# A change to a kernel

A Trainium2 kernel in raw Bass. Each change is traced through the code before it is run; then its result is given, and at the end why.

## The inputs

From the reference program:

~~~python
kernel_name = 'mk_gps_d1_gnn_r8_ab5e6f'
~~~

The reference program's inputs, by name, type and shape:

~~~text
x: float32 [1250, 512]
src: int32 [40000]
dst: int32 [40000]
L0_gnn_W1: float32 [512, 256]
L0_gnn_b1: float32 [256]
L0_gnn_W2: float32 [256, 128]
L0_gnn_b2: float32 [128]
L0_gnn_W3: float32 [128, 128]
L0_gnn_b3: float32 [128]
L0_gnn_W4: float32 [512, 512]
L0_gnn_b4: float32 [512]
L0_mix_base_centers: float32 [8, 16, 64]
L0_mix_center_deltas: float32 [8, 16, 64]
L0_mix_log_scales: float32 [8, 16]
L0_mix_log_amps: float32 [8, 16]
L0_mix_movement_scale_param: float32 [1]
L0_mix_temperature: float32 [1]
L0_mix_qkv_w: float32 [1536, 512]
L0_mix_out_w: float32 [512, 512]
L0_ffn_Wg: float32 [512, 8]
L0_ffn_W1: float32 [8, 512, 256]
L0_ffn_b1: float32 [8, 256]
L0_ffn_W2: float32 [8, 256, 512]
L0_ffn_b2: float32 [8, 512]
L0_ffn_ln_g: float32 [512]
L0_ffn_ln_b: float32 [512]
L0_ffn_out_g: float32 [512]
L0_ffn_out_b: float32 [512]
~~~

## The kernel

This version passes the check below. Parts that the changes do not touch are left out, as marked.

~~~python
from contextlib import ExitStack
import concourse.bass as bass
from concourse import mybir
ALU = mybir.AluOpType
ACT = mybir.ActivationFunctionType
AX = mybir.AxisListType
F32 = mybir.dt.float32
F32R = mybir.dt.float32r
F16 = mybir.dt.float16
I32 = mybir.dt.int32
R = 125
DUO = 2
ROUND = 12582912.0
def tools(nc, ctx, phase):
    def sb(name, shape, dtype=F32):
        return ctx.enter_context(nc.sbuf_tensor(f"{phase}_{name}", shape, dtype))
    def banks(name, count):
        return ctx.enter_context(nc.psum_tensor(f"{phase}_{name}", [128, count, 512], F32))
    def sem(name):
        return ctx.enter_context(nc.semaphore(f"{phase}_{name}"))
    return sb, banks, sem
# ... lines 22 to 31 left out
def adjacency(nc, src, dst, ident, zero_hot, adj, dinv):
    n_nodes = adj.shape[2]
    tiles = n_nodes // R
    groups = src.shape[0] // (DUO * R)
# ... lines 36 to 38 left out
    with ExitStack() as ctx:
        sb, banks, sem = tools(nc, ctx, "adjacency")
# ... lines 41 to 64 left out
        rows = sb("rows", [R, 3, n_nodes])
        degree = sb("degree", [R, tiles])
        root = sb("root", [R, tiles])
        ps = banks("ps", 8)
# ... lines 69 to 99 left out
        def _(pool):
# ... lines 101 to 108 left out
            for b in range(tiles):
                own = rows[:, b % 3, b * R:(b + 1) * R]
                pool.wait_ge(counts_out, b + 1)
                nc.gpsimd.tensor_tensor(own, own, ident[0:R, 0:R], ALU.add).then_inc(loops_in, 1)
        @block.vector
        def _(dve):
# ... lines 115 to 127 left out
            link(nc.vector.tensor_scalar(first_less[:, :, :], group_col[:, :, :], -float(groups), None, ALU.add))
            link(nc.vector.tensor_scalar(last_less[:, :, :], group_col[:, :, :], -1.0, -1.0, ALU.mult, ALU.add))
            link(nc.vector.tensor_scalar(low_end[:, :], low[:, :], -float(R - 1), None, ALU.add))
# ... lines 131 to 136 left out
            for n, col in enumerate((src_col, dst_col)):
# ... lines 138 to 146 left out
            link(nc.vector.tensor_scalar(bounds_f[:, 0:tiles], ps[0:1, 1, 0:tiles], float(groups), float(groups - 1), ALU.add, ALU.min))
            link(nc.vector.tensor_scalar(span_f[:, 0, :], ps[0:1, 1, tiles:2 * tiles], -1.0, None, ALU.mult))
            link(nc.vector.tensor_tensor(span_f[:, 1, :], span_f[:, 0, :], bounds_f[:, 0:tiles], ALU.subtract))
            link(nc.vector.tensor_scalar(span_f[:, 2, :], span_f[:, 1, :], 1.0 / visits, 0.5 - 0.5 / visits, ALU.mult, ALU.add))
            link(nc.vector.tensor_scalar(span_f[:, 3, :], span_f[:, 2, :], ROUND, None, ALU.add))
            link(nc.vector.tensor_scalar(bounds_f[:, tiles:2 * tiles], span_f[:, 3, :], -ROUND, 1.0, ALU.add, ALU.max))
# ... lines 153 to 156 left out
            for b in range(tiles):
# ... lines 158 to 171 left out
                if b >= 1:
                    dve.wait_ge(root_ready, b)
                    nc.vector.reciprocal(dinv[:, b - 1:b], root[:, b - 1:b]).then_inc(dinv_ready, 1)
            dve.wait_ge(root_ready, tiles)
            nc.vector.reciprocal(dinv[:, tiles - 1:tiles], root[:, tiles - 1:tiles]).then_inc(dinv_ready, 1)
        @block.scalar
        def _(act):
            def scale_rows(b):
                act.wait_ge(loops_in, b + 1)
                act.wait_ge(dinv_ready, b + 1)
                nc.scalar.mul(rows[:, b % 3, :], rows[:, b % 3, :], dinv[:, b:b + 1]).then_inc(rows_scaled, 1)
            def blocks_out(b):
                for n, (t0, t1) in enumerate(turn_groups):
# ... lines 185 to 187 left out
            for b in range(tiles):
# ... lines 189 to 193 left out
                nc.scalar.activation(rows[:, b % 3, :].rearrange("p (c n) -> p c n", n=part), count_rows(b),
# ... lines 195 to 203 left out
        def _(pe):
            pe.wait_ge(edge_f, 2)
            for n, edges in enumerate((src_f, dst_f)):
                for q in range(2 * DUO):
                    last = nc.tensor.transpose(ps[0:R, 2 + n, q * rows_in:(q + 1) * rows_in], edges[:, q * R:(q + 1) * R],
                                               ident[0:rows_in, 0:rows_in])
                last.then_inc(edge_turned, 1)
            pe.wait_ge(cand_ready, 2)
            for g in range(2):
                last = nc.tensor.transpose(ps[0:2 * tiles, 0, g * rows_in:(g + 1) * rows_in], candidates[:, g, :],
                                           ident[0:rows_in, 0:rows_in])
            last.then_inc(cand_turned, 1)
            pe.wait_ge(extreme_ready, 1)
            nc.tensor.transpose(ps[0:1, 1, 0:2 * tiles], extreme[:, :], ident[0:2 * tiles, 0:2 * tiles]).then_inc(extreme_turned, 1)
# ... lines 218 to 220 left out
            def turn(b):
                pe.wait_ge(rows_scaled, b + 1)
                for n, (t0, t1) in enumerate(turn_groups):
                    g = 3 * b + n
                    if g >= 2:
                        pe.wait_ge(block_out, g - 1)
                    for t in range(t0, t1):
                        last = nc.tensor.transpose(ps[0:R, 6 + (b + n) % 2, (t - t0) * R:(t - t0 + 1) * R],
                                                   rows[:, b % 3, t * R:(t + 1) * R], ident[0:R, 0:R])
                    last.then_inc(block_turned, 1)
            before = 0
            for b in range(tiles):
                if b >= 2:
                    pe.wait_ge(counts_out, b - 1)
                    turn(b - 2)
                rounds = pe.value_load(bounds[0:1, tiles + b:tiles + b + 1], min_val=1, max_val=groups // visits + 1)
                first = 3 * (b % 2)
                for c, width in enumerate((512, 512, 256)):
# ... lines 239 to 253 left out
            turn(tiles - 2)
            turn(tiles - 1)
def turn_normalised(nc, name, x_tiles, ident, turned_hi, turned_lo, eps, gain=None, offset=None):
    tiles = x_tiles.shape[1]
    width = x_tiles.shape[2]
    blocks = width // 128
    with ExitStack() as ctx:
        sb, banks, sem = tools(nc, ctx, name)
# ... lines 262 to 269 left out
        ps = banks("ps", 2)
# ... lines 271 to 277 left out
        hi_ready = sem("hi_ready")
        lo_ready = sem("lo_ready")
# ... lines 280 to 285 left out
        def _(sp):
            for n, row in enumerate((gain, offset)):
# ... lines 288 to 294 left out
        def _(dve):
            for t in range(tiles):
                if t >= 2:
                    dve.wait_ge(moments_ready, t - 1)
                nc.vector.bn_stats(stats[:, t % 2, :], x_tiles[:, t, :]).then_inc(stats_ready, 1)
# ... lines 300 to 302 left out
            nc.vector.reciprocal(scale[:, :], root[:, :]).then_inc(scale_ready, 1)
            dve.wait_ge(scale_ready, 1)
            for t in range(tiles + 1):
                if t < tiles:
                    if t >= 2:
                        dve.wait_ge(turned, t - 1)
                    nc.vector.tensor_scalar(unit[:, t % 2, :], x_tiles[:, t, :], moments[:, t, 0:1], scale[:, t:t + 1],
                                            ALU.subtract, ALU.mult).then_inc(unit_ready, 1)
                if t >= 1:
                    n = t - 1
                    at = slice(n * R, (n + 1) * R)
                    dve.wait_ge(hi_ready, n + 1)
                    whole = turned_view(n) if gain is None else affine[:, n % 2, :].rearrange("p (k n) -> p k n", n=R)
                    nc.vector.tensor_tensor(turned_lo[:, :, at], whole, turned_hi[:, :, at].bitcast(F32),
                                            ALU.subtract).then_inc(lo_ready, 1)
        @block.scalar
        def _(act):
# ... lines 320 to 322 left out
            for t in range(tiles):
                act.wait_ge(turned, t + 1)
                whole = turned_view(t)
                if gain is not None:
                    act.wait_ge(gains_in, 32)
                    if t >= 2:
                        act.wait_ge(lo_ready, t - 1)
# ... lines 330 to 335 left out
                nc.scalar.copy(turned_hi[:, :, t * R:(t + 1) * R], whole).then_inc(hi_ready, 1)
        @block.tensor
        def _(pe):
            for t in range(tiles):
                pe.wait_ge(unit_ready, t + 1)
                if t >= 2:
                    pe.wait_ge(lo_ready, t - 1)
                for k in range(blocks):
                    last = nc.tensor.transpose(turned_view(t)[:, k, :], unit[:, t % 2, k * 128:(k + 1) * 128],
                                               ident[0:R, 0:R])
# ... lines 346 to 348 left out
def graph_layers(nc, turned_hi, turned_lo, adj, dinv, weights, biases, kept):
    n_nodes = adj.shape[2]
    tiles = n_nodes // R
    chunks = spans(n_nodes, 500)
    sizes = [tuple(w.shape) for w in weights]
    with ExitStack() as ctx:
        sb, banks, sem = tools(nc, ctx, "graph")
# ... lines 356 to 362 left out
        ps = banks("ps", 8)
# ... lines 364 to 373 left out
        def _(sp):
# ... lines 375 to 378 left out
            for b in biases:
                m = b.shape[0] // 128
# ... lines 381 to 384 left out
        def _(dve):
# ... lines 386 to 388 left out
            nc.vector.tensor_tensor(w1_lo[:, :, :], w1[:, :, :], w1_hi[:, :, :].bitcast(F32), ALU.subtract).then_inc(w1_part, 1)
# ... lines 390 to 400 left out
        def _(act):
            act.wait_ge(w_in, 16 * 5)
            done = 0
            for n in range(3):
                _, _, _, out_blocks, first = layers[n]
                for m in range(out_blocks):
                    act.wait_ge(gathered, done + 1)
                    for c, (a, b) in enumerate(chunks):
                        nc.scalar.activation(kept[:, first + m, a:b], ps[:, 3 * (done % 2) + c, 0:b - a], ACT.Relu,
# ... lines 410 to 412 left out
        def _(pe):
            pe.wait_ge(w1_part, 2)
            pe.wait_ge(w_in, 16 * 5)
            rows = 0
            done = 0
            for n in range(3):
                w, depth, source, out_blocks, first = layers[n]
# ... lines 420 to 422 left out
                for t in range(tiles):
                    if rows >= 2:
                        pe.wait_ge(rows_out, rows - 1)
                    to = ps[0:R, 6 + t % 2, 0:wide]
                    at = slice(t * R, (t + 1) * R)
                    for k in range(depth):
                        if n:
                            last = nc.tensor.matmul(to, kept[:, source + k, at], w[:, k, :],
                                                    start=(k == 0), stop=(k == depth - 1))
                        else:
                            nc.tensor.matmul(to, turned_hi[:, k, at], w1_hi[:, k, :], start=(k == 0), stop=False)
                            nc.tensor.matmul(to, turned_hi[:, k, at], w1_lo[:, k, :], start=False, stop=False)
                            last = nc.tensor.matmul(to, turned_lo[:, k, at], w1_hi[:, k, :],
                                                    start=False, stop=(k == depth - 1))
                    last.then_inc(rows_done, 1)
                    rows += 1
                for m in range(out_blocks):
                    if done >= 2:
                        pe.wait_ge(kept_ready, len(chunks) * (done - 1))
                    for t in range(tiles):
                        if m == 0:
                            pe.wait_ge(rows_out, rows - tiles + t + 1)
                        for c, (a, b) in enumerate(chunks):
# ... lines 446 to 450 left out
CODES = 64
def splat_constants(nc, a, ident, center_hi, center_lo, columns, part_mask, head_sum, inv_temp):
    heads, splats, depth = a["base_centers"].shape
    pairs = heads // 2
    with ExitStack() as ctx:
        sb, banks, sem = tools(nc, ctx, "splats")
# ... lines 457 to 480 left out
        ps = banks("ps", 2)
# ... lines 482 to 491 left out
        def _(pool):
# ... lines 493 to 499 left out
            for h in range(2):
# ... lines 501 to 504 left out
                last = nc.gpsimd.memset(head_sum[depth * h:depth * (h + 1), at:at + 3 * splats].bitcast(F32), 1.0)
            last.then_inc(cleared, 1)
        @block.sync
        def _(sp):
            sp.wait_ge(cleared, 1)
            for h in range(2):
                for r in range(3):
                    rows = slice(CODES * h + splats * r, CODES * h + splats * (r + 1))
                    own = slice(depth * h, depth * (h + 1))
                    for to, name in ((base, "base_centers"), (delta, "center_deltas")):
                        sp.dma_start(to[rows, :, own], a[name].rearrange("(p h) s d -> h s p d", h=2)[h]).then_inc(loaded, 16)
                    for to, name in ((log_scale, "log_scales"), (log_amp, "log_amps")):
                        sp.dma_start(to[rows, :], a[name].rearrange("(p h) s -> h s p", h=2)[h],
                                     allow_slow_non_contiguous=True).then_inc(loaded, 16)
            sp.dma_start(move[:, :], a["movement_scale_param"].partition_broadcast(128)).then_inc(loaded, 16)
            sp.dma_start(temp[:, :], a["temperature"].partition_broadcast(R)).then_inc(loaded, 16)
# ... lines 521 to 530 left out
        def _(dve):
# ... lines 532 to 538 left out
            link(nc.vector.tensor_scalar(move_one[:, :], move_exp[:, :], 1.0, None, ALU.add))
            link(nc.vector.reciprocal(move_rec[:, :], move_one[:, :]))
            link(nc.vector.tensor_scalar(move_by[:, :], move_rec[:, :], 0.1, None, ALU.mult))
            link(nc.vector.scalar_tensor_tensor(out=centers[:, :, :], in0=delta[:, :, :], scalar=move_by[:, 0:1],
                                                in1=base[:, :, :], op0=ALU.mult, op1=ALU.add))
            nc.vector.tensor_copy(center_f[:, :, :], centers[:, :, :]).then_inc(centers_ready, 1)
            link(nc.vector.tensor_tensor(squares[:, :, :], centers[:, :, :], centers[:, :, :], ALU.mult))
            link(nc.vector.tensor_reduce(center_sq[:, :], squares[:, :, :], AX.X, ALU.add))
            link(nc.vector.tensor_scalar(clipped[:, :], scales[:, :], 0.0001, 2.0, ALU.max, ALU.min))
            link(nc.vector.tensor_tensor(scale_sq[:, :], clipped[:, :], clipped[:, :], ALU.mult))
            link(nc.vector.tensor_scalar(var_eps[:, :], scale_sq[:, :], 1e-8, None, ALU.add))
            link(nc.vector.reciprocal(inv_var[:, :], var_eps[:, :]))
# ... lines 551 to 559 left out
            link(nc.vector.reciprocal(inv_temp[:, :], temp_max[:, :]))
            dve.wait_ge(halved, 1)
            nc.vector.tensor_tensor(center_lo[:, :, :], center_f[:, :, :], center_hi[:, :, :].bitcast(F32), ALU.subtract)
        @block.tensor
        def _(pe):
            pe.wait_ge(cleared, 2)
            for n in range(3):
                last = nc.tensor.matmul(ps[:, 1, n:n + 1], mask_rows[:, n, :], ident[0:1, 0:1], start=True, stop=True)
            last.then_inc(masks_turned, 1)
            pe.wait_ge(centers_ready, 1)
            for p in range(pairs):
                last = nc.tensor.transpose(ps[:, 0, p * 128:(p + 1) * 128], center_f[:, p, :], ident[:, :])
            last.then_inc(centers_turned, 1)
def attention(nc, a, ident, x_hi, x_lo, attended):
    n_nodes = x_hi.shape[2]
    tiles = n_nodes // R
    pairs = a["base_centers"].shape[0] // 2
    splats = a["base_centers"].shape[1]
    depth = a["base_centers"].shape[2]
    features = x_hi.shape[1] * 128
    blocks = x_hi.shape[1]
    wide = attended.shape[2]
# ... lines 582 to 589 left out
    maxima = [("max", m) for m in range(3 * tiles)] + [("turn", 0)]
# ... lines 591 to 594 left out
    def side_steps(more):
        number = 0
        plan = []
        for h in range(2):
            left = list(prepare) if h == 0 and more else []
            for n in range(slots):
# ... lines 601 to 606 left out
                for _ in range(0 if n < 3 else 2 if n in doubled else 1):
                    if left:
                        steps.append(left.pop(0))
                plan.append([(number + i, kind, index) for i, (kind, index) in enumerate(steps)])
# ... lines 611 to 614 left out
    with ExitStack() as ctx:
        sb, banks, sem = tools(nc, ctx, "attention")
# ... lines 617 to 622 left out
        splat_constants(nc, a, ident, center_hi, center_lo, columns, part_mask, head_sum, inv_temp)
# ... lines 624 to 627 left out
        w_hi = sb("w_hi", [128, 3, blocks, 128], F32R)
        w_lo = sb("w_lo", [128, 3, blocks, 128], F32R)
# ... lines 630 to 641 left out
        v_hi = sb("v_hi", [R, tiles, 2, depth + 1], F32R)
        v_lo = sb("v_lo", [R, tiles, 2, depth + 1], F32R)
        v_next_hi = sb("v_next_hi", [R, tiles, 2, depth], F32R)
        v_next_lo = sb("v_next_lo", [R, tiles, 2, depth], F32R)
# ... lines 646 to 653 left out
        mixed = sb("mixed", [depth + 1, 2, 2 * quarter])
        ps = banks("ps", 8)
# ... lines 656 to 668 left out
        def pair_of_banks(first, rows):
            return ps[0:rows, first:first + 2, 0:quarter]
        def turned_v(at_bank, g):
            t0, t1 = v_groups[g]
            return ps[0:R, at_bank, 0:(t1 - t0) * 128].rearrange("p (t h d) -> p t h d", h=2, d=depth)
# ... lines 674 to 676 left out
        def _(sp):
# ... lines 678 to 685 left out
            def store(p, h, half):
                sp.wait_ge(s["mixed_out"], p * 4 + 2 * h + half + 2)
                sp.dma_start(attended[bass.ds(p * 2 + h, 1), :, 2 * quarter * half:2 * quarter * (half + 1)].rearrange("a d n -> (a d) n"),
# ... lines 689 to 706 left out
        def _(pool):
# ... lines 708 to 717 left out
            def head_v(h):
                nc.gpsimd.tensor_copy(v_hi[:, :, h, 0:depth], v_next_hi[:, :, h, :].bitcast(F32))
                nc.gpsimd.tensor_copy(v_lo[:, :, h, 0:depth], v_next_lo[:, :, h, :].bitcast(F32)).then_inc(s["v_in"], 1)
# ... lines 721 to 735 left out
        def _(dve):
            def write_q(n, h):
                rows = slice(CODES * h, CODES * (h + 1))
                dve.wait_ge(s["weights_parted"], n * 6 + 3)
                nc.vector.scalar_tensor_tensor(out=q_stack[rows, h, 0:n_nodes], in0=weight_hi[rows, 0, :].bitcast(F32),
                                               scalar=part_mask[rows, 0:1], in1=weight_amp[rows, 0, :],
                                               op0=ALU.mult, op1=ALU.add).then_inc(s["q_in"], 1)
# ... lines 743 to 745 left out
            def side(step, first, n, head, in_loop, started):
# ... lines 747 to 753 left out
                if kind == "w":
                    nc.vector.tensor_tensor(w_lo[:, i, :, :], turned_w(held), w_hi[:, i, :, :].bitcast(F32), ALU.subtract).then_inc(s["side_free"], 1)
                elif kind in ("q", "k"):
                    at = n * 6 + (0 if kind == "q" else 3) + i
                    nc.vector.tensor_tensor(side_lo[:, a0:a1], ps[:, held, 0:a1 - a0], side_hi[:, a0:a1].bitcast(F32), ALU.subtract).then_inc(s["side_free"], 1)
                    nc.vector.tensor_copy(square_hi[:, a0:a1], square[:, i % 2, 0:a1 - a0]).then_inc(s["squares_parted"], 1)
                    dve.wait_ge(s["squares_parted"], at + 1)
                    nc.vector.tensor_tensor(square_lo[:, a0:a1], square[:, i % 2, 0:a1 - a0], square_hi[:, a0:a1].bitcast(F32),
                                            ALU.subtract).then_inc(s["squares_ready"], 1)
                elif kind in ("q_dist", "k_dist"):
# ... lines 764 to 770 left out
                    if m == 1:
# ... lines 772 to 774 left out
                        nc.vector.scalar_tensor_tensor(out=k_next[:, a0:a1], in0=weight_hi[:, 1, a0:a1].bitcast(F32),
                                                       scalar=part_mask[:, 1:2], in1=weight_amp[:, 1, a0:a1],
                                                       op0=ALU.mult, op1=ALU.add).then_inc(s["k_next_in"], 1)
                elif kind == "v":
                    nc.vector.tensor_copy(v_rows[:, a0:a1], ps[:, held, 0:a1 - a0]).then_inc(s["side_free"], 1)
                elif kind == "v_turn":
                    t0, t1 = v_groups[i]
                    nc.vector.tensor_tensor(v_next_lo[:, t0:t1, :, :], turned_v(held, i), v_next_hi[:, t0:t1, :, :].bitcast(F32),
                                            ALU.subtract).then_inc(s["side_free"], 1)
                elif kind == "max":
                    t, c = divmod(i, 3)
# ... lines 786 to 791 left out
                elif kind == "turn":
# ... lines 793 to 799 left out
                    nc.vector.tensor_tensor(shift_lo[:, :], shift[:, :], shift_hi[:, :].bitcast(F32), ALU.subtract).then_inc(s["shift_parted"], 1)
            def one_pair(p, more):
                for h in range(2):
                    for n in range(slots):
# ... lines 804 to 810 left out
                        nc.vector.tensor_tensor(prob_lo[:, n % 3, :], prob[:, n % 2, :], prob_hi[:, n % 3, :].bitcast(F32),
                                                ALU.subtract).then_inc(s["prob_lo_ready"], 1)
# ... lines 813 to 819 left out
            for number, (kind, i) in enumerate(opening):
# ... lines 821 to 828 left out
        def _(act):
            def side(step, first, n, in_loop, started):
# ... lines 831 to 836 left out
                if kind == "w":
                    nc.scalar.copy(w_hi[:, i, :, :], turned_w(held)).then_inc(s["side_scaled"], 1)
# ... lines 839 to 853 left out
            def mix_out(p, h, half):
                act.wait_ge(s["mix_step"], (p * 2 + h) * slots + (half + 1) * tiles)
                act.wait_ge(stored[half], (p * 2 + h + 1) * 16)
                nc.scalar.copy(mixed[:, half, :].rearrange("p (a n) -> p a n", a=2), pair_of_banks(6, depth + 1)).then_inc(s["mixed_out"], 1)
# ... lines 858 to 879 left out
            for number, (kind, i) in enumerate(opening):
# ... lines 881 to 885 left out
        def _(pe):
            def side(step, first, n, head, h, in_loop):
# ... lines 888 to 893 left out
                if kind == "w":
                    pe.wait_ge(s["raw_in"], n * 48 + 48)
                    for k in range(blocks):
                        last = nc.tensor.transpose(turned_w(held)[:, k, :], raw[:, i, k * 128:(k + 1) * 128], ident[:, :])
                elif kind in ("q", "k", "v"):
                    m = "qkv".index(kind)
                    for k in range(blocks):
                        for x in (x_hi, x_lo):
                            nc.tensor.matmul(to, w_hi[:, m, k, :], x[:, k, a0:a1], start=(k == 0 and x is x_hi), stop=False)
                        last = nc.tensor.matmul(to, w_lo[:, m, k, :], x_hi[:, k, a0:a1], start=False, stop=(k == blocks - 1))
                elif kind in ("q_dist", "k_dist"):
                    pe.wait_ge(s["own_in"], n + 1)
                    pe.wait_ge(s["squares_ready"], n * 6 + (1 if kind == "q_dist" else 4) + i)
                    products = ((own_hi, side_hi), (own_lo, side_hi), (own_hi, side_lo), (head_sum, square_hi), (head_sum, square_lo))
                    for m, (w, x) in enumerate(products):
                        last = nc.tensor.matmul(to, w[:, :], x[:, a0:a1], start=(m == 0), stop=(m == 4))
                elif kind == "v_turn":
                    t0, t1 = v_groups[i]
                    for t in range(t0, t1):
                        last = nc.tensor.transpose(ps[0:R, held, (t - t0) * 128:(t - t0 + 1) * 128], v_rows[:, t * R:(t + 1) * R], ident[:, :])
                elif kind == "max":
                    t, c = divmod(i, 3)
# ... lines 916 to 922 left out
                elif kind == "turn":
                    pe.wait_ge(s["max_ready"], head + 1)
                    last = nc.tensor.transpose(ps[0:tiles, held, 0:R], row_max[:, :], ident[0:R, 0:R])
# ... lines 926 to 928 left out
            def one_pair(p, more):
                def mix(h, n):
                    half, t = divmod(n, tiles)
# ... lines 932 to 937 left out
                    for m, (v, prb) in enumerate(((v_hi, prob_hi), (v_lo, prob_hi), (v_hi, prob_lo))):
                        if m == 2:
                            pe.wait_ge(s["prob_lo_ready"], at + 1)
                        for c in range(2):
                            last = nc.tensor.matmul(ps[0:depth + 1, 6 + c, 0:quarter], v[:, t, h, :],
                                                    prb[:, n % 3, c * quarter:(c + 1) * quarter],
                                                    start=(t == 0 and m == 0), stop=(t == tiles - 1 and m == 2),
                                                    skip_group_check=True)
                    last.then_inc(s["mix_step"], 1)
                for h in range(2):
                    head = p * 2 + h
                    pe.wait_ge(s["k_in"], p + 1)
                    pe.wait_ge(s["shift_in"], head * 32 + 32)
                    def logits(n):
                        half, t = divmod(n, tiles)
                        if n >= 2 or h == 1:
                            pe.wait_ge(s["prob_ready"], head * slots + n - 1)
                        for c in range(2):
                            at = (2 * half + c) * quarter
                            last = nc.tensor.matmul(ps[0:R, 2 + 2 * (n % 2) + c, 0:quarter], k_stack[:, t * R:(t + 1) * R],
                                                    q_stack[:, h, at:at + quarter], start=True, stop=True)
                        last.then_inc(s["logits_ready"], 1)
                    logits(0)
                    if h == 1:
                        mix(0, slots - 1)
                    for n in range(slots):
                        if n + 1 < slots:
                            logits(n + 1)
                        if n >= 1:
                            mix(h, n - 1)
                        for step in head_steps(h, more)[n]:
                            side(step, first_number(p), p + 1, head + 1, 1 - h, True)
                mix(1, slots - 1)
            pe.wait_ge(s["ready"], 4)
            for number, (kind, i) in enumerate(opening):
                side((number, kind, i), 0, 0, 0, 0, False)
# ... lines 974 to 984 stand in the diff
        w_hi = sb("w_hi", [128, 2, blocks, width], F32R)
        w_lo = sb("w_lo", [128, 2, blocks, width], F32R)
        offset = sb("offset", [R, width])
        heads = sb("heads", [128, 2, n_nodes])
# ... lines 989 to 1002 stand in the diff
                    sp.wait_ge(s["raw_turned"], n - 1)
                sp.dma_start(raw[:, n % 2, :], w[n % blocks * 128:(n % blocks + 1) * 128, :]).then_inc(raw_in[n % 2], 16)
# ... lines 1005 to 1079 stand in the diff
        sb, banks, sem = tools(nc, ctx, name)
        stats = sb("stats", [R, 2, 6])
        moments = sb("moments", [R, tiles, 2])
        root = sb("root", [R, tiles])
        scale = sb("scale", [R, tiles])
        eps_col = sb("eps_col", [R, 1])
        rows = sb("rows", [R, 2, width])
        names = "eps_in rows_in stats_ready moments_ready root_ready scale_ready unit_ready gained shifted finished stored"
        s = {n: sem(n) for n in names.split()}
        block = ctx.enter_context(nc.Block())
        @block.sync
        def _(sp):
            if gain is not None:
                sp.dma_start(rows[:, 0, :], gain.partition_broadcast(R)).then_inc(s["rows_in"], 16)
                sp.dma_start(rows[:, 1, :], offset.partition_broadcast(R)).then_inc(s["rows_in"], 16)
                for t in range(tiles):
                    sp.wait_ge(s["finished"], t + 1)
                    sp.dma_start(out[t * R:(t + 1) * R, :], x_tiles[:, t, :]).then_inc(s["stored"], 16)
                sp.wait_ge(s["stored"], 16 * tiles)
        @block.gpsimd
        def _(pool):
            nc.gpsimd.memset(eps_col[:, :], eps).then_inc(s["eps_in"], 1)
            if gain is not None:
                pool.wait_ge(s["rows_in"], 32)
                for t in range(tiles):
                    pool.wait_ge(s["gained"], t + 1)
                    nc.gpsimd.tensor_tensor(x_tiles[:, t, :], out_tiles[:, t, :], rows[:, 1, :], ALU.add).then_inc(s["shifted"], 1)
        @block.vector
        def _(dve):
            for t in range(tiles):
                if t >= 2:
                    dve.wait_ge(s["moments_ready"], t - 1)
                nc.vector.bn_stats(stats[:, t % 2, :], x_tiles[:, t, :]).then_inc(s["stats_ready"], 1)
                dve.wait_ge(s["stats_ready"], t + 1)
                nc.vector.bn_aggr(moments[:, t, :], stats[:, t % 2, :]).then_inc(s["moments_ready"], 1)
            dve.wait_ge(s["root_ready"], 1)
            nc.vector.reciprocal(scale[:, :], root[:, :]).then_inc(s["scale_ready"], 1)
            dve.wait_ge(s["scale_ready"], 1)
            for t in range(tiles):
                nc.vector.tensor_scalar(out_tiles[:, t, :], x_tiles[:, t, :], moments[:, t, 0:1], scale[:, t:t + 1],
                                        ALU.subtract, ALU.mult).then_inc(s["unit_ready"], 1)
                if gain is not None:
                    dve.wait_ge(s["rows_in"], 32)
                    dve.wait_ge(s["unit_ready"], t + 1)
                    nc.vector.tensor_tensor(out_tiles[:, t, :], out_tiles[:, t, :], rows[:, 0, :], ALU.mult).then_inc(s["gained"], 1)
                    if t >= 1:
                        dve.wait_ge(s["shifted"], t)
                        nc.vector.tensor_tensor(x_tiles[:, t - 1, :], x_tiles[:, t - 1, :], residual[:, t - 1, :], ALU.add).then_inc(s["finished"], 1)
            if gain is not None:
                dve.wait_ge(s["shifted"], tiles)
                nc.vector.tensor_tensor(x_tiles[:, tiles - 1, :], x_tiles[:, tiles - 1, :], residual[:, tiles - 1, :], ALU.add).then_inc(s["finished"], 1)
# ... lines 1131 to 1135 left out
def gate(nc, x_hi, x_lo, w_gate, b2, ident, unit, share, mixed):
    tiles, experts = share.shape[1], share.shape[2]
    width = b2.shape[1]
    blocks = w_gate.shape[0] // 128
    with ExitStack() as ctx:
        sb, banks, sem = tools(nc, ctx, "gate")
        w = sb("w", [128, blocks, experts])
        w_hi = sb("w_hi", [128, blocks, experts], F32R)
        w_lo = sb("w_lo", [128, blocks, experts], F32R)
# ... lines 1145 to 1150 left out
        total = sb("total", [R, tiles])
# ... lines 1152 to 1162 left out
        ps = banks("ps", 5)
# ... lines 1164 to 1179 left out
        def _(dve):
# ... lines 1181 to 1188 left out
            link(nc.vector.tensor_copy(w_hi[:, :, :], w[:, :, :]))
            nc.vector.tensor_tensor(w_lo[:, :, :], w[:, :, :], w_hi[:, :, :].bitcast(F32), ALU.subtract).then_inc(s["parted"], 1)
# ... lines 1191 to 1193 left out
            nc.vector.tensor_tensor(less[:, :, :], logit[:, :, :], along(top_logit[:, :]), ALU.subtract).then_inc(s["less_ready"], 1)
            dve.wait_ge(s["exp_ready"], 1)
            link(nc.vector.tensor_reduce(total[:, :], exps[:, :, :], AX.X, ALU.add))
            link(nc.vector.reciprocal(total_rec[:, :], total[:, :]))
# ... lines 1198 to 1205 left out
            link(nc.vector.tensor_tensor(pair_sum[:, :], best[:, :, 0], best[:, :, 1], ALU.add))
            link(nc.vector.reciprocal(pair_rec[:, :], pair_sum[:, :]))
# ... lines 1208 to 1212 left out
            nc.vector.tensor_tensor(share[:, :, :], weighed[:, 0, :, :], weighed[:, 1, :, :], ALU.add).then_inc(s["shared"], 1)
# ... lines 1214 to 1217 left out
            for t in range(tiles):
                dve.wait_ge(s["biased"], t + 1)
                nc.vector.tensor_tensor(mixed[:, t, :], ps[0:R, 3 + t % 2, :], unit[:, t, :], ALU.add).then_inc(s["bias_out"], 1)
        @block.tensor
        def _(pe):
            pe.wait_ge(s["parted"], 1)
            for t in range(tiles):
                at = slice(t * R, (t + 1) * R)
                for k in range(blocks):
                    for m, (left, right) in enumerate(((x_hi, w_hi), (x_hi, w_lo), (x_lo, w_hi))):
                        last = nc.tensor.matmul(ps[0:R, 0, t * experts:(t + 1) * experts], left[:, k, at], right[:, k, :],
# ... lines 1229 to 1231 left out
            for t in range(tiles):
                if t == 8:
                    pe.wait_ge(s["turn_out"], 1)
                last = nc.tensor.transpose(ps[0:experts, 1 + t // 4 % 2, t % 4 * R:(t % 4 + 1) * R], share[:, t, :], ident[0:R, 0:R])
# ... lines 1236 to 1243 left out
def experts_mix(nc, x_hi, x_lo, w1, b1, w2, share, mixed):
    tiles = mixed.shape[1]
    n_nodes = x_hi.shape[2]
    experts, width, hidden = w1.shape
    k1, k2 = width // 128, hidden // 128
    chunks = spans(n_nodes, 500)
    with ExitStack() as ctx:
        sb, banks, sem = tools(nc, ctx, "experts")
# ... lines 1252 to 1261 left out
        ps = banks("ps", 8)
# ... lines 1263 to 1280 left out
        def _(dve):
            def split_w1(e):
# ... lines 1283 to 1285 left out
                nc.vector.tensor_tensor(w1_lo[:, :, :], raw1[:, :, :], w1_hi[:, :, :].bitcast(F32), ALU.subtract).then_inc(s["w1_lo_ready"], 1)
            def expert(e, last):
# ... lines 1288 to 1290 left out
                nc.vector.tensor_tensor(w2_lo[:, :, :], raw2[:, :, :], w2_hi[:, :, :].bitcast(F32), ALU.subtract).then_inc(s["w2_lo_ready"], 1)
                for m in range(k2):
                    for c, (a, b) in enumerate(chunks):
# ... lines 1294 to 1297 left out
                        nc.vector.tensor_tensor(act_lo[:, m, a:b], act_f[:, m, a:b], act_hi[:, m, a:b].bitcast(F32), ALU.subtract).then_inc(s["act_lo_ready"], 1)
                if not last:
                    split_w1(e + 1)
                for t in range(tiles):
                    dve.wait_ge(s["output"], e * tiles + (t + 1))
                    nc.vector.scalar_tensor_tensor(out=mixed[:, t, :], in0=ps[0:R, 6 + t % 2, :],
                                                   scalar=share[:, t, e:e + 1] if last else share[:, t, bass.ds(e, 1)],
                                                   in1=mixed[:, t, :], op0=ALU.mult, op1=ALU.add).then_inc(s["added"], 1)
# ... lines 1306 to 1312 left out
        def _(act):
            act.sem_inc(s["act_lo_ready"], parts)
            with act.Fori(0, experts) as e:
                act.wait_ge(s["bias_in"], e * 16 + 16)
                for m in range(k2):
                    for c, (a, b) in enumerate(chunks):
# ... lines 1319 to 1324 left out
        def _(pe):
            with pe.Fori(0, experts) as e:
                pe.wait_ge(s["w1_lo_ready"], e + 2)
                for m in range(k2):
                    for c, (a, b) in enumerate(chunks):
                        n = m * len(chunks) + c
                        pe.wait_ge(s["act_ready"], e * parts + (n + 1))
                        for k in range(k1):
                            for i, (w, x) in enumerate(((w1_hi, x_hi), (w1_hi, x_lo), (w1_lo, x_hi))):
                                last = nc.tensor.matmul(ps[:, n, 0:b - a], w[:, k, m * 128:(m + 1) * 128], x[:, k, a:b],
                                                        start=(k == 0 and i == 0), stop=(k == k1 - 1 and i == 2))
                        last.then_inc(s["projected"], 1)
                pe.wait_ge(s["w2_lo_ready"], e + 2)
                for t in range(tiles):
                    at = slice(t * R, (t + 1) * R)
                    chunk = [c for c, (a, b) in enumerate(chunks) if a <= t * R < b][0]
                    pe.wait_ge(s["act_lo_ready"], e * parts + (parts + (k2 - 1) * len(chunks) + chunk + 1))
                    pe.wait_ge(s["added"], e * tiles + (tiles + t - 1))
                    for k in range(k2):
                        for i, (h, w) in enumerate(((act_hi, w2_hi), (act_hi, w2_lo), (act_lo, w2_hi))):
                            last = nc.tensor.matmul(ps[0:R, 6 + t % 2, :], h[:, k, at], w[:, k, :],
                                                    start=(k == 0 and i == 0), stop=(k == k2 - 1 and i == 2))
                    last.then_inc(s["output"], 1)
def constants(nc, ident, zero_hot, x, x_tiles):
    with ExitStack() as ctx:
        sb, banks, sem = tools(nc, ctx, "constants")
        zeroed = sem("zeroed")
        x_in = sem("x_in")
        block = ctx.enter_context(nc.Block())
        @block.sync
        def _(sp):
            sp.dma_start(x_tiles[:, :, :], x.rearrange("(t p) n -> p t n", p=R)).then_inc(x_in, 16)
            sp.wait_ge(x_in, 16)
        @block.gpsimd
        def _(pool):
            nc.gpsimd.memset(ident[:, :], 0.0).then_inc(zeroed, 1)
            nc.gpsimd.memset(zero_hot[:, :], 0.0)
            pool.wait_ge(zeroed, 1)
            nc.gpsimd.affine_select(out=ident[:, :], in_=ident[:, :], compare_op=ALU.not_equal, fill=1.0,
                                    base=0, pattern=[[-1, 128]], channel_multiplier=1)
def graph_transformer(nc, a, out):
    n_nodes, width = a["x"].shape
    tiles = n_nodes // R
    blocks = width // 128
    heads, _, depth = a["L0_mix_base_centers"].shape
    experts = a["L0_ffn_W1"].shape[0]
# ... lines 1371 to 1376 stand in the diff
        with ExitStack() as first:
            sb, banks, sem = tools(nc, first, "mixers")
            kept = sb("kept", [128, blocks, n_nodes])
            with ExitStack() as own:
                sb, banks, sem = tools(nc, own, "inputs")
                x_hi = sb("x_hi", [128, blocks, n_nodes], F32R)
                x_lo = sb("x_lo", [128, blocks, n_nodes], F32R)
                with ExitStack() as graph:
                    sb, banks, sem = tools(nc, graph, "edges")
                    zero_hot = sb("zero_hot", [R, 512], F16)
                    x_tiles = sb("x_tiles", [R, tiles, width])
                    adj = sb("adj", [R, tiles, n_nodes])
                    dinv = sb("dinv", [R, tiles])
                    constants(nc, ident, zero_hot, a["x"], x_tiles)
                    turn_normalised(nc, "norm1", x_tiles, ident, x_hi, x_lo, eps)
                    adjacency(nc, a["src"], a["dst"], ident, zero_hot, adj, dinv)
                    graph_layers(nc, x_hi, x_lo, adj, dinv, [a[f"L0_gnn_W{n}"] for n in (1, 2, 3)],
                                 [a[f"L0_gnn_b{n}"] for n in (1, 2, 3)], kept)
                attention(nc, {k[len("L0_mix_"):]: v for k, v in a.items() if k.startswith("L0_mix_")}, ident, x_hi, x_lo, attended)
# ... lines 1396 to 1402 stand in the diff
            share = sb("share", [R, tiles, experts])
            f_hi = sb("f_hi", [128, blocks, n_nodes], F32R)
            f_lo = sb("f_lo", [128, blocks, n_nodes], F32R)
            normalise(nc, "norm2", x_new, unit, eps)
            turn_normalised(nc, "norm3", unit, ident, f_hi, f_lo, eps, a["L0_ffn_ln_g"], a["L0_ffn_ln_b"])
            gate(nc, f_hi, f_lo, a["L0_ffn_Wg"], a["L0_ffn_b2"], ident, unit, share, mixed)
            experts_mix(nc, f_hi, f_lo, a["L0_ffn_W1"], a["L0_ffn_b1"], a["L0_ffn_W2"], share, mixed)
            normalise(nc, "norm4", mixed, unit, eps, a["L0_ffn_out_g"], a["L0_ffn_out_b"], x_new, out)
INPUTS = (["x", "src", "dst"] + [f"L0_gnn_{w}{n}" for n in (1, 2, 3, 4) for w in "Wb"]
          + ["L0_mix_" + n for n in ("base_centers", "center_deltas", "log_scales", "log_amps", "movement_scale_param",
                                     "temperature", "qkv_w", "out_w")]
          + ["L0_ffn_" + n for n in ("Wg", "W1", "b1", "W2", "b2", "ln_g", "ln_b", "out_g", "out_b")])
def kernel(**inputs):
    import numpy as np
    import concourse.bacc as bacc
    from concourse.bass_utils import run_bass_kernel_spmd as run
    nc = bacc.Bacc("TRN2", target_bir_lowering=False, num_devices=1)
    arrays = {f"in_{name}": np.ascontiguousarray(inputs[name]) for name in INPUTS}
    args = {name[3:]: nc.dram_tensor(name, v.shape, mybir.dt.from_np(v.dtype), kind="ExternalInput").ap()
            for name, v in arrays.items()}
    out = nc.dram_tensor("out_0", inputs["x"].shape, F32, kind="ExternalOutput").ap()
    graph_transformer(nc, args, out)
    return run(nc, [arrays], core_ids=[0]).results[0]["out_0"]
~~~

## The check

Each version is built for the chip and then run in the instruction-level simulator with its race detector on. The run must end, and the outputs must be finite and agree with the reference within bounds. A version can fail by a data race, a semaphore race, a deadlock, NaN or inf, wrong values, a read of memory that it has not written, or a refusal by the build. The simulator fills memory that was never written with NaN and refuses most reads of bytes that still belong to an earlier tile. The race detector takes semaphore waits and drains, with what follows from them, as order. Queue order serves between TensorE's matmuls and transposes, except in the row-tile case below; on another engine it does not order a compute instruction's write after an earlier compute instruction's read, whatever the distance. It also counts as data races, when nothing orders them, two engines on one PSUM bank and 32-partition quadrant, reads included; two matmuls from different row tiles of one tiling mode into one bank and quadrant; and two Pool instructions in which different Q7 cores both read or both write the same 16 partitions, the cores being counted from each operand's start partition. A wait on an engine's compute instruction covers its earlier compute instructions. Most reads of SBUF or PSUM bytes last written under another tensor's name are refused, padding included.

## Change 1, to the kernel above

~~~diff
--- before.py
+++ after.py
@@ -974,11 +974,13 @@
             with pe.Fori(0, pairs - 1) as p:
                 one_pair(p, True)
             one_pair(pairs - 1, False)
-def combine(nc, x, attended, graph_w, graph_b, out_w, ident, kept, x_tiles):
+def combine(nc, x, attended, inverses, graph_w, graph_b, out_w, ident, kept, x_tiles):
     tiles, width = x_tiles.shape[1], x_tiles.shape[2]
     n_nodes = kept.shape[2]
     blocks = width // 128
     depth = attended.shape[1] - 1
+    heads_n, cuts = attended.shape[0], 8
+    early = 6
     with ExitStack() as ctx:
         sb, banks, sem = tools(nc, ctx, "combine")
         raw = sb("raw", [128, 2, width])
@@ -989,14 +991,18 @@
         total = sb("total", [128, 2, n_nodes])
         part_hi = sb("part_hi", [128, 2 * blocks, n_nodes], F32R)
         part_lo = sb("part_lo", [128, 2 * blocks, n_nodes], F32R)
-        ps = banks("ps", 4)
-        names = "x_in offset_in raw_turned w_hi_ready w_lo_ready offset_added reciprocal_ready divided hi_ready lo_ready summed tile_out"
+        sums = sb("sums", [heads_n * cuts, attended.shape[2] // cuts])
+        inverse = sb("inverse", [heads_n * cuts, attended.shape[2] // cuts])
+        ps = banks("ps", 8)
+        names = "x_in offset_in sums_in inverse_ready inverse_stored raw_turned w_hi_ready w_lo_ready offset_added divided hi_ready lo_ready summed tile_out"
         s = {name: sem(name) for name in names.split()}
         raw_in = [sem("raw_in_0"), sem("raw_in_1")]
         heads_in = [sem("heads_in_0"), sem("heads_in_1")]
         block = ctx.enter_context(nc.Block())
         @block.sync
         def _(sp):
+            for h in range(heads_n):
+                sp.dma_start(sums[cuts * h:cuts * (h + 1), :], attended[h, depth, :].rearrange("(c n) -> c n", c=cuts)).then_inc(s["sums_in"], 16)
             for n in range(2 * blocks):
                 w = (graph_w, out_w)[n // blocks]
                 if n >= 2:
@@ -1005,75 +1011,109 @@
                 if n == 0:
                     sp.dma_start(x_tiles[:, :, :], x.rearrange("(t p) n -> p t n", p=R)).then_inc(s["x_in"], 16)
                     sp.dma_start(offset[:, :], graph_b.partition_broadcast(R)).then_inc(s["offset_in"], 16)
+                    sp.wait_ge(s["inverse_ready"], 1)
+                    sp.dma_start(inverses.rearrange("h (c n) -> (h c) n", c=cuts), inverse[:, :]).then_inc(s["inverse_stored"], 16)
         @block.gpsimd
         def _(pool):
-            for k in range(blocks):
-                if k >= 2:
-                    pool.wait_ge(s["lo_ready"], k - 1)
+            def load_heads(k):
                 for h in range(2):
                     rows = slice(depth * h, depth * (h + 1))
                     pool.dma_start(heads[rows, k % 2, :], attended[2 * k + h, 0:depth, 0:n_nodes]).then_inc(heads_in[k % 2], 16)
+                pool.wait_ge(s["inverse_stored"], 16)
+                for h in range(2):
+                    rows = slice(depth * h, depth * (h + 1))
                     pool.dma_start(total[rows, k % 2, :],
-                                   attended[2 * k + h, depth, 0:n_nodes].partition_broadcast(depth)).then_inc(heads_in[k % 2], 16)
+                                   inverses[2 * k + h, 0:n_nodes].partition_broadcast(depth)).then_inc(heads_in[k % 2], 16)
+            load_heads(0)
+            load_heads(1)
             pool.wait_ge(s["x_in"], 16)
             pool.wait_ge(s["offset_in"], 16)
             for t in range(tiles):
                 nc.gpsimd.tensor_tensor(x_tiles[:, t, :], x_tiles[:, t, :], offset[:, :], ALU.add).then_inc(s["offset_added"], 1)
+            for k in range(2, blocks):
+                pool.wait_ge(s["lo_ready"], blocks + k - 1)
+                load_heads(k)
         @block.vector
         def _(dve):
-            for n in range(2 * blocks):
+            def w_low(n):
                 dve.wait_ge(s["w_hi_ready"], n + 1)
                 w, o = divmod(n, blocks)
                 nc.vector.tensor_tensor(w_lo[:, w, :, o * 128:(o + 1) * 128], ps[:, n % 2, :].rearrange("p (k n) -> p k n", n=128),
                                         w_hi[:, w, :, o * 128:(o + 1) * 128].bitcast(F32), ALU.subtract).then_inc(s["w_lo_ready"], 1)
+            for n in range(blocks):
+                w_low(n)
+            dve.wait_ge(s["sums_in"], 16 * heads_n)
+            nc.vector.reciprocal(inverse[:, :], sums[:, :]).then_inc(s["inverse_ready"], 1)
+            for k in range(blocks):
+                dve.wait_ge(s["hi_ready"], k + 1)
+                nc.vector.tensor_tensor(part_lo[:, k, :], kept[:, k, :], part_hi[:, k, :].bitcast(F32),
+                                        ALU.subtract).then_inc(s["lo_ready"], 1)
+            for n in range(blocks, 2 * blocks):
+                w_low(n)
             for k in range(blocks):
                 dve.wait_ge(heads_in[k % 2], 64 * (k // 2 + 1))
-                nc.vector.reciprocal(total[:, k % 2, :], total[:, k % 2, :]).then_inc(s["reciprocal_ready"], 1)
-                dve.wait_ge(s["reciprocal_ready"], k + 1)
                 nc.vector.tensor_tensor(heads[:, k % 2, :], heads[:, k % 2, :], total[:, k % 2, :], ALU.mult).then_inc(s["divided"], 1)
                 dve.wait_ge(s["hi_ready"], blocks + k + 1)
                 nc.vector.tensor_tensor(part_lo[:, blocks + k, :], heads[:, k % 2, :], part_hi[:, blocks + k, :].bitcast(F32),
                                         ALU.subtract).then_inc(s["lo_ready"], 1)
-            for k in range(blocks):
-                dve.wait_ge(s["hi_ready"], k + 1)
-                nc.vector.tensor_tensor(part_lo[:, k, :], kept[:, k, :], part_hi[:, k, :].bitcast(F32),
-                                        ALU.subtract).then_inc(s["lo_ready"], 1)
             dve.wait_ge(s["offset_added"], tiles)
             for t in range(tiles):
                 dve.wait_ge(s["summed"], t + 1)
-                nc.vector.tensor_tensor(x_tiles[:, t, :], ps[0:R, 2 + t % 2, :], x_tiles[:, t, :], ALU.add).then_inc(s["tile_out"], 1)
+                nc.vector.tensor_tensor(x_tiles[:, t, :], ps[0:R, 2 + t % early, :], x_tiles[:, t, :], ALU.add).then_inc(s["tile_out"], 1)
         @block.scalar
         def _(act):
-            for n in range(2 * blocks):
+            def w_high(n):
                 act.wait_ge(s["raw_turned"], n + 1)
                 w, o = divmod(n, blocks)
                 nc.scalar.copy(w_hi[:, w, :, o * 128:(o + 1) * 128], ps[:, n % 2, :].rearrange("p (k n) -> p k n", n=128)).then_inc(s["w_hi_ready"], 1)
+            for n in range(blocks):
+                w_high(n)
             for k in range(blocks):
                 nc.scalar.copy(part_hi[:, k, :], kept[:, k, :]).then_inc(s["hi_ready"], 1)
+            for n in range(blocks, 2 * blocks):
+                w_high(n)
             for k in range(blocks):
                 act.wait_ge(s["divided"], k + 1)
                 nc.scalar.copy(part_hi[:, blocks + k, :], heads[:, k % 2, :]).then_inc(s["hi_ready"], 1)
         @block.tensor
         def _(pe):
-            for n in range(2 * blocks):
+            def turn(n):
                 pe.wait_ge(raw_in[n % 2], 16 * (n // 2 + 1))
                 if n >= 2:
                     pe.wait_ge(s["w_lo_ready"], n - 1)
                 for k in range(blocks):
                     last = nc.tensor.transpose(ps[:, n % 2, k * 128:(k + 1) * 128], raw[:, n % 2, k * 128:(k + 1) * 128], ident[:, :])
                 last.then_inc(s["raw_turned"], 1)
+            def products(t, k):
+                at = slice(t * R, (t + 1) * R)
+                w, kk = divmod(k, blocks)
+                for m, (left, right) in enumerate(((part_hi, w_hi), (part_hi, w_lo), (part_lo, w_hi))):
+                    last = nc.tensor.matmul(ps[0:R, 2 + t % early, :], left[:, k, at], right[:, w, kk, :],
+                                            start=(k == 0 and m == 0), stop=(k == 2 * blocks - 1 and m == 2))
+                if k == 2 * blocks - 1:
+                    last.then_inc(s["summed"], 1)
+            for n in range(blocks):
+                turn(n)
+            pe.wait_ge(s["w_lo_ready"], blocks)
+            for k in range(blocks):
+                pe.wait_ge(s["lo_ready"], k + 1)
+                for t in range(early):
+                    products(t, k)
+                if k == 1:
+                    turn(blocks)
+                    turn(blocks + 1)
+                if k == blocks - 1:
+                    for n in range(blocks + 2, 2 * blocks):
+                        turn(n)
             pe.wait_ge(s["w_lo_ready"], 2 * blocks)
-            pe.wait_ge(s["lo_ready"], 2 * blocks)
-            for t in range(tiles):
-                if t >= 2:
-                    pe.wait_ge(s["tile_out"], t - 1)
-                at = slice(t * R, (t + 1) * R)
+            for k in range(blocks, 2 * blocks):
+                pe.wait_ge(s["lo_ready"], k + 1)
+                for t in range(early):
+                    products(t, k)
+            for t in range(early, tiles):
+                pe.wait_ge(s["tile_out"], t - early + 1)
                 for k in range(2 * blocks):
-                    w, kk = divmod(k, blocks)
-                    for m, (left, right) in enumerate(((part_hi, w_hi), (part_hi, w_lo), (part_lo, w_hi))):
-                        last = nc.tensor.matmul(ps[0:R, 2 + t % 2, :], left[:, k, at], right[:, w, kk, :],
-                                                start=(k == 0 and m == 0), stop=(k == 2 * blocks - 1 and m == 2))
-                last.then_inc(s["summed"], 1)
+                    products(t, k)
 def normalise(nc, name, x_tiles, out_tiles, eps, gain=None, offset=None, residual=None, out=None):
     tiles, width = x_tiles.shape[1], x_tiles.shape[2]
     with ExitStack() as ctx:
@@ -1371,6 +1411,7 @@
     padded = (n_nodes + 7) // 8 * 8
     eps = 1e-5
     attended = nc.dram_tensor("attended", (heads, depth + 1, padded), F32, kind="Internal").ap()
+    inverses = nc.dram_tensor("inverses", (heads, padded), F32, kind="Internal").ap()
     with ExitStack() as ctx:
         sb, banks, sem = tools(nc, ctx, "layer")
         ident = sb("ident", [128, 128])
@@ -1396,7 +1437,7 @@
             second = ctx.enter_context(ExitStack())
             sb, banks, sem = tools(nc, first, "residual")
             x_new = sb("x_new", [R, tiles, width])
-            combine(nc, a["x"], attended, a["L0_gnn_W4"], a["L0_gnn_b4"], a["L0_mix_out_w"], ident, kept, x_new)
+            combine(nc, a["x"], attended, inverses, a["L0_gnn_W4"], a["L0_gnn_b4"], a["L0_mix_out_w"], ident, kept, x_new)
             sb, banks, sem = tools(nc, first, "mixture")
             unit = sb("unit", [R, tiles, width])
             mixed = sb("mixed", [R, tiles, width])
~~~

### Trace

1. The diff, hunk by hunk.
- `combine` gains the parameter `inverses`, and `heads_n, cuts = attended.shape[0], 8` and `early = 6`.
- New SBUF `sums` and `inverse`; `ps` goes from 4 to 8 banks; semaphores `sums_in`, `inverse_ready` and `inverse_stored` arrive, `reciprocal_ready` goes.
- SP: per-head loads of the sum row go first; inside `if n == 0:` come a wait on `inverse_ready` and a store to `inverses`.
- Pool: `load_heads(k)` reads `inverses` instead of the sum row; k = 0, 1 are loaded before the offset additions, the rest after.
- DVE: `w_low` split in two halves around the reciprocal and the `kept` part_lo; the final addition uses `2 + t % early`.
- ACT: `w_high` split the same way around the `kept` copies.
- PE: `turn` and `products`; six accumulation groups are open at once in banks 2 to 7.
- `graph_transformer`: DRAM tensor `inverses` of (heads, padded), passed at the call.

2. Sizes. The gate adds `ps[0:R, 3 + t % 2, :]`, 512 columns, to `unit[:, t, :]`, so width is 512 and `blocks = width // 128` is 4. Head rows `depth * h` to `depth * (h + 1)` for h = 0, 1 fill 128 partitions, so depth is 64, with two heads per block and 8 heads. The widths 512, 512 and 256 in `adjacency` point to about 1250 nodes, or 10 tiles; `padded` would then be 1256 and each cut 157. `sums` has 8 * 8 = 64 partitions. Both new tiles take about 1256 bytes per partition together, which is small growth.

3. PSUM room. `banks("ps", 8)` asks for 8 banks of 2 KiB, all of PSUM. Could another PSUM tensor be live? The earlier stages each enter theirs in their own `with ExitStack() as ctx`, closed when the function returns; `attention` itself takes 8. No bank is left held, so this fits.

4. SP, traced in issue order. Eight DMAs raise `sums_in` to 128. Then n = 0: `sp.dma_start(raw[:, n % 2, :], ...)` raises `raw_in[0]` to 16; `x_tiles` and `offset` are issued; next stands `sp.wait_ge(s["inverse_ready"], 1)`, inside the `if n == 0:` branch and thus before the trip n = 1. The load of raw for n = 1, the first to raise `raw_in[1]`, comes only after that wait. Question: does anything raise `inverse_ready` without raw block 1?

5. The producer of `inverse_ready`. The single increment is `nc.vector.reciprocal(inverse[:, :], sums[:, :]).then_inc(s["inverse_ready"], 1)`. On the DVE queue it stands after `for n in range(blocks): w_low(n)`, with n = 0, 1, 2, 3, and after `dve.wait_ge(s["sums_in"], 16 * heads_n)`.
- `w_low(0)` waits `w_hi_ready` >= 1.
- `w_low(1)` waits `w_hi_ready` >= 2.
- The DVE queue is strict FIFO by the Trainium skill on PSUM, so the reciprocal cannot overtake a held `w_low`.

6. Chain back from `w_low(1)`.
- ACT: `w_high(0)` waits `raw_turned` >= 1, copies, and `w_hi_ready` is 1. `w_high(1)` waits `raw_turned` >= 2.
- PE: `turn(0)` waits `raw_in[0]` >= 16, met, and `raw_turned` is 1. `turn(1)` waits `pe.wait_ge(raw_in[n % 2], 16 * (n // 2 + 1))`, that is `raw_in[1]` >= 16.
- `raw_in[1]` is raised only by SP's raw load at odd n, first at n = 1. No other engine touches it: Pool's DMAs raise `heads_in`, and the others raise named entries of `s`.
- SP is at the `inverse_ready` wait and has not reached n = 1.
So SP waits for DVE, DVE for ACT, ACT for PE, and PE for SP. The values stay at `raw_in[0]` = 16, `raw_in[1]` = 0, `raw_turned` = 1, `w_hi_ready` = 1, `w_lo_ready` = 1, `inverse_ready` = 0.

7. Could the cycle be broken by the trip count? With `blocks` = 1, `w_low(0)` alone would precede the reciprocal, but step 2 gives 4, and the code itself calls `load_heads(1)`. Could the unseen lines hold another raw load? The lines between the two hunks are printed: the `raw_turned` wait for n >= 2 and the one raw load per trip. The cycle stands on every schedule.

8. Could a race be met before the stop? Work running up to it: the `sums` loads, raw block 0, x and offset; Pool's two head loads into `heads[..., 0, :]`, then its wait `pool.wait_ge(s["inverse_stored"], 16)`, which also never passes; PE's `turn(0)` into bank 0, ACT reading it after `raw_turned`, and DVE reading it after `w_hi_ready`. Each step on bank 0 is separated by a wait. `x_tiles` is touched by one DMA only. No conflict here.

9. Contents of `sums`. `attended[h, depth, :]` is read over all padded columns. `store` writes `2 * quarter * half:2 * quarter * (half + 1)` of all depth + 1 rows, for two halves, and the width matches if four quarters are the padded width. The definition of `quarter` and the clearing of the padded query columns are left out, so the finiteness of the padded sums is not settled. The reciprocal never runs, so an inverse of such a sum cannot be met first.

10. The remaining places.
- `heads` reuse: `load_heads(2)` waits `lo_ready` >= 5, which is the part_lo of attention block 0, and DVE reached that only after `hi_ready` 5, so both readers of slot 0 are finished. This closes.
- `turn(4)` at k = 1 waits `w_lo_ready` >= 3, already passed by `pe.wait_ge(s["w_lo_ready"], blocks)`. DVE does the `kept` part_lo for 0 to 3 before `w_low(4)`, and PE's later `lo_ready` waits up to 4 do not depend on it. No second cycle.
- Groups: t = 0 to 5 take banks 2 to 7, one each, with `start` once at k = 0, m = 0, so no group clears another's bits. For t = 6 the wait is `tile_out` >= 1, freeing bank 2.

11. Weighing. The new operands fit, and the rearranged PE schedule holds up. The wait placed at n == 0 on SP sits before the raw loads that the reciprocal's queue predecessors need. It is a certain four-engine cycle, met early in `combine`, before any inverse is computed. The forecast is a deadlock.

Verdict before the run: it deadlocks (chance of passing: 2 in 100).

### Result

The version deadlocked.

~~~text
DeadlockException: Deadlock detected!
simulate(): machine quiescent with 37 timeline(s) still parked — deadlock:
  core 0 I-8049: parked on SemWait { wait: SyncWait { sync_type: semaphore, id: 152, ant_name: Some("combine_inverse_ready"), wait_mode: sem_ge_imm, wait_value: Some(1), wait_reg: None }, receive_overhead_ns: 0 }
  core 0 I-8068: parked on SemWait { wait: SyncWait { sync_type: semaphore, id: 153, ant_name: Some("combine_inverse_stored"), wait_mode: sem_ge_imm, wait_value: Some(16), wait_reg: None }, receive_overhead_ns: 8 }
  core 0 I-8104: parked on SemWait { wait: SyncWait { sync_type: semaphore, id: 155, ant_name: Some("combine_w_hi_ready"), wait_mode: sem_ge_imm, wait_value: Some(2), wait_reg: None }, receive_overhead_ns: 7 }
[cut]
~~~

## Trying a fix

Step 6 found this fault. In the cut message, I-8049 is SP's wait for `combine_inverse_ready` 1, I-8068 Pool's for `combine_inverse_stored` 16, and I-8104 DVE's for `combine_w_hi_ready` 2. SP must wait only after issuing raw load 3, which `w_low(3)` needs.

~~~diff
--- before.py
+++ after.py
@@ -1012,4 +1012,5 @@
                     sp.dma_start(x_tiles[:, :, :], x.rearrange("(t p) n -> p t n", p=R)).then_inc(s["x_in"], 16)
                     sp.dma_start(offset[:, :], graph_b.partition_broadcast(R)).then_inc(s["offset_in"], 16)
+                if n == blocks - 1:
                     sp.wait_ge(s["inverse_ready"], 1)
                     sp.dma_start(inverses.rearrange("h (c n) -> (h c) n", c=cuts), inverse[:, :]).then_inc(s["inverse_stored"], 16)
~~~

Raw loads 0 to 3 now precede the wait, and load 3 needs only `raw_turned` 2, so `w_low(3)` and the reciprocal can finish. Loads 4 to 7 follow the store; `turn(4)` already waits behind work that follows the reciprocal, so no new cycle appears. Counts and space are unchanged. The remaining risk is a hidden fault, chiefly unwritten or zero sums in padded columns, whose preparation is left out; that keeps the chance below certainty. Chance of passing: 90 in 100.

The patched version passed the check.

The pass confirms that the ring is gone and that the padded sums do no harm in the check; the patched version was not run on a chip. It cures the fault and gives up no part of the change; raw loads 4 to 7 still stand behind the wait. "SP must wait only after issuing raw load 3" holds for the printed DVE order only: a reciprocal ahead of `w_low` would also break the ring.

## Why change 1 failed

The rule is that of in-order queues: a wait holds back every later instruction of its own queue, so an awaited increment may not depend on any of them. Before the change SP waited in its load loop only for `raw_turned` >= n - 1, which loads already issued could satisfy.

A chip would hang too: the hang page of the Trainium skill names an unsatisfiable set of waits as a usual cause.

The trace in hindsight. Steps 4 to 6 decided it and hold, and the semaphore values given in step 6 agree with the three waits that the message prints; it prints none of PE or ACT, whose links rest on the code. Step 2's `blocks` of 4 follows from the gate's 512-column bank; its 10 tiles and 1256 padded columns are inferred from the three widths in `adjacency`, and the ring does not depend on them. Step 9 left the padded sums open because the definition of `quarter` is not printed; the patched version still inverts all padded columns, so that doubt did not fail the check there. Its pass also bears out step 10, which found no second cycle.

To carry over. When a wait is inserted into a queue, follow the awaited increment back through everything ahead of it on its own engine and through the waits met there, and check that none of it needs a load or any other instruction that the waiting queue issues later.
